# Causal attention and gated MLP layer with normalised residual branches

A Trainium2 kernel in raw Bass, and a series of changes to it. Each change is traced through the code, then its result is given.

Five engine streams run inside one `nc.Block`, ordered only by counting semaphores through `then_inc` and `wait_ge`. In the attention phase the tensor engine works on the scores and weighted sums of batch b while batch b + 1 is transposed, projected and searched for its row maxima, and Vector prepares the statistics of batch b + 2. Scalar evacuates PSUM and takes the exponentials, Pool computes the reciprocal roots and adds the residuals into `x_sb`, and buffers such as `lat_hh[p]` and `o_sb[p]` alternate by batch parity. The MLP phase then runs over `G` groups of 512 tokens with operands split into high and low parts, and the low weight pass is chosen by a flag read at run time. The sync engine loads the inputs and stores each group once `out_ready` reports it.

## The inputs

The reference program's inputs, by name, type and shape:

~~~text
L0_attn_hidden_states: float32 [8, 1024, 128]
L0_attn_W_basis: float32 [64, 128]
L0_attn_W_v: float32 [128, 128]
L0_attn_b_v: float32 [128]
L0_attn_W_o: float32 [128, 128]
L0_attn_b_o: float32 [128]
L0_ffn_w1_w: float32 [512, 128]
L0_ffn_w1_s: float32 [512]
L0_ffn_w2_w: float32 [512, 128]
L0_ffn_w2_s: float32 [512]
L0_ffn_h1_w: float32 [512, 512]
L0_ffn_h1_s: float32 [512]
L0_ffn_h2_w: float32 [512, 512]
L0_ffn_h2_s: float32 [512]
L0_ffn_w3_w: float32 [128, 512]
L0_ffn_w3_s: float32 [128]
~~~

## The kernel

This version passes the check below. Parts that the changes do not touch are left out, as marked.

~~~python
from contextlib import ExitStack
import concourse.bass as bass
from concourse import mybir
F32 = mybir.dt.float32
F32R = mybir.dt.float32r
BF16 = mybir.dt.bfloat16
I32 = mybir.dt.int32
U32 = mybir.dt.uint32
ALU = mybir.AluOpType
ACT = mybir.ActivationFunctionType
AX_X = mybir.AxisListType.X
P = 128
BANK = 512
EPS = 1e-5
NEG = -3.0e38
def layer_kernel(nc, x, w_basis_dup_t, w_v, w_o_t, b_v, b_o, w_mlp_t, s_mlp, s_down, out):
    T = x.shape[1]
    B = x.shape[0]
    C = x.shape[2]
    R = w_basis_dup_t.shape[1] // 2
    HID = w_mlp_t.shape[1]
    KC = HID // P
    NT = T // P
    HALVES = T // BANK
    G = B * T // BANK
    GT = BANK // P
    SCALE = float(R) ** -0.5
# ... lines 28 to 30 left out
    NCH = len(chunks)
# ... lines 32 to 36 left out
    NMX = len(max_chunks)
    W1, W2, WH1, WH2, W3 = 0, 1, 2, 2 + KC, 2 + 2 * KC
    WK = W3 + 1
    W_STEP = 3
    w_late = range(W_STEP * (B // 2 - 1), WK)
    assert w_mlp_t.shape[0] == WK * P and KC * C == HID
    with ExitStack() as ctx:
        def sb(name, shape, dt=F32, scope=ctx):
            return scope.enter_context(nc.sbuf_tensor(name, shape, dt))
        def sem(name):
            return ctx.enter_context(nc.semaphore(name))
# ... lines 48 to 109 left out
        with ExitStack() as one:
            ps = lambda name, shape: one.enter_context(nc.psum_tensor(name, shape, F32))
# ... lines 112 to 115 left out
        with ExitStack() as two:
            ps = lambda name, shape: two.enter_context(nc.psum_tensor(name, shape, F32))
# ... lines 118 to 189 left out
            def __init__(self, eng, semaphore, base):
                self.eng, self.sem, self.value = eng, semaphore, base
            def then(self, ins):
                ins.then_inc(self.sem, 1)
                self.value = self.value + 1
                self.eng.wait_ge(self.sem, self.value)
# ... lines 196 to 205 left out
        AGGREGATE_STEPS = 2
        x_cols, y_cols = slice(0, GT), slice(GT, 2 * GT)
        LN1_STEPS = 2 + AGGREGATE_STEPS
        POST_STEPS = 1 + AGGREGATE_STEPS + 1
        BOTH_STEPS = 1 + AGGREGATE_STEPS
        block = ctx.enter_context(nc.Block())
        @block.sync
        def _(sp):
            xr = x.rearrange("b (t p) c -> b p t c", p=P)
            def load_x(b, b_dram):
                sp.dma_start(x_sb[:, bass.ts(b, NT), :], xr[b_dram]).then_inc(x_loaded, 16)
            load_x(0, 0)
            for dst, src in ((w_basis[:], w_basis_dup_t), (w_v_sb[:], w_v), (w_o_sb[:], w_o_t),
                             (b_v_col[:], b_v), (b_o_bc[:], b_o.to_broadcast([P, C]))):
                sp.dma_start(dst, src).then_inc(w_attn_loaded, 16)
            for b in range(1, B):
                sp.wait_ge(x_loaded, 16 * b)
                load_x(b, b)
                if b == 2:
                    sp.dma_start(w_raw[:], w_mlp_t.rearrange("(k p) n -> p k n", p=P)).then_inc(w_mlp_loaded, 16)
            sp.dma_start(scales[:], s_mlp).then_inc(s_loaded, 16)
            sp.dma_start(s_down_col[:], s_down).then_inc(s_loaded, 16)
            outr = out.rearrange("b (h t p) c -> (b h) p t c", p=P, t=GT)
            with sp.Fori(0, G) as g:
                sp.wait_ge(out_ready, g + 1)
                sp.dma_start(outr[bass.ds(g, 1)].rearrange("g p t c -> (g p) t c"),
                             x_sb[:, bass.ts(g, GT), :]).then_inc(out_stored, 16)
            sp.wait_ge(out_stored, 16 * G)
        @block.gpsimd
        def _(pool):
            st = Steps(pool, pool_step, 0)
            st.then(pool.memset(ident[:], 0.0))
            st.then(pool.affine_select(out=ident[:], in_=ident[:], compare_op=ALU.not_equal, fill=1.0,
                                       base=0, pattern=[[-1, P]], channel_multiplier=1))
            st.then(pool.tensor_copy(ident_bf[:], ident[:]))
            st.then(pool.memset(mask_q[:], 0.0))
            st.then(pool.affine_select(out=mask_q[:], in_=mask_q[:], compare_op=ALU.is_ge, fill=NEG,
# ... lines 243 to 251 left out
            def copy_hm(b, p):
                for h in range(HALVES):
                    s = slice(h * BANK, (h + 1) * BANK)
                    pool.wait_ge(hi_ready, HALVES * b + h + 1)
                    pool.tensor_tensor(lat_hm[p][0:R, s], lat_hh[p][0:R, s].bitcast(F32),
                                       ones[0:R, 0:1].to_broadcast([R, BANK]),
                                       ALU.mult).then_inc(hm_ready, 1)
            def rstd1(b):
                pool.wait_ge(ln1_var, b + 1)
                pool.tensor_tensor(ln_rstd[:], ln_var[:], minus_half[:], ALU.pow).then_inc(ln1_rstd, 1)
            def rstd_post(b):
                pool.wait_ge(post_var, b + 1)
                pool.tensor_tensor(post_rstd[:], post_v[:], minus_half[:], ALU.pow).then_inc(post_ready, 1)
            def add_x1(b):
                pool.wait_ge(o_ln_ready, b + 1)
                xs = x_sb[:, bass.ts(b, NT), :]
                pool.tensor_tensor(xs, xs, o_ln[:], ALU.add).then_inc(x1_ready, 1)
            def rstd_both(n, cols=slice(None)):
                pool.wait_ge(both_var, n + 1)
                pool.tensor_tensor(ln_rstd[:, cols], ln_var[:, cols], minus_half[:, cols],
                                   ALU.pow).then_inc(both_ready, 1)
            def lo_weights(k):
                pool.wait_ge(w_hi_ready, k + 1)
                w = bass.ds(k, 1)
                pool.tensor_tensor(w_lo[:, w], w_raw[:, w], w_hi[:, w].bitcast(F32),
                                   ALU.subtract).then_inc(w_lo_ready, 1)
# ... lines 278 to 280 left out
            copy_hm(0, 0)
            def step(b, p, weights=(), first=False, last=False):
                if not first:
                    rstd_post(b - 1)
                copy_hm(b + 1, 1 - p)
                for k in weights:
                    lo_weights(k)
                if last:
                    rstd_both(0)
                else:
                    rstd1(b + 2)
                if not first:
                    add_x1(b - 1)
            step(0, 0, [0, 1], first=True)
            step(1, 1, [2])
            with pool.Fori(1, B // 2 - 1) as i:
                step(2 * i, 0, [W_STEP * i, W_STEP * i + 1])
                step(2 * i + 1, 1, [W_STEP * i + 2])
            step(B - 2, 0, w_late, last=True)
            rstd_post(B - 2)
            add_x1(B - 2)
            def add_y(g):
                pool.wait_ge(y_ln_ready, g + 1)
                xs = x_sb[:, bass.ts(g, GT), :]
                pool.tensor_tensor(xs, xs, y_ln[:], ALU.add).then_inc(out_ready, 1)
            rstd_both(1, x_cols)
            rstd_post(B - 1)
            add_x1(B - 1)
            rstd_both(2, x_cols)
            with pool.Fori(2, G - 2) as g:
                rstd_both(g + 1)
                add_y(g - 2)
            for g in range(G - 2, G + 2):
                rstd_both(g + 1, y_cols)
                add_y(g - 2)
        @block.scalar
        def _(act):
            def normalise(b, h, halves=1):
                if h == 0:
                    act.wait_ge(ln1_ready, b + 1)
                for t in half_tiles[h]:
                    ins = act.activation(xn[:, t, :], x_sb[:, bass.ds(b * NT + t, 1), :],
                                         ACT.Identity, bias=ln_bias[:, t:t + 1], scale=ln_rstd[:, t:t + 1])
                ins.then_inc(xn_ready, halves)
            def copy_xt(b):
                for h in range(HALVES):
                    act.wait_ge(t_done, HALVES * b + h + 1)
                    act.copy(xt[:, h * BANK:(h + 1) * BANK], ps_prep[:, h, :]).then_inc(xt_ready, 1)
            def round_lat(b, p, h):
                act.wait_ge(lat_done, HALVES * b + h + 1)
                act.copy(lat_hh[p][:, h * BANK:(h + 1) * BANK], ps_prep[:, h, :]).then_inc(hi_ready, 1)
            def exp(b, j):
                for n, (jj, q, width) in enumerate(chunks):
                    if jj == j:
                        act.wait_ge(scores_done, NCH * b + n + 1)
                        at = probs_at[j] + q - j * P
                        act.activation(probs[:, at:at + width], ps_s[:, n % 2, 0:width], ACT.Exp,
                                       scale=SCALE).then_inc(probs_ready, 1)
            def copy_o(b, p, t):
                act.wait_ge(o_done, NT * b + t + 1)
                act.copy(o_sb[p][:, t, :], ps_o[:, t % 2, 0:C + 1]).then_inc(o_ready, 1)
            def copy_max_row(b, p, bank):
                for h in range(HALVES):
                    act.wait_ge(max_row_done, HALVES * b + h + 1)
                    act.mul(lat_hm[p][R:R + 1, h * BANK:(h + 1) * BANK], bank[R:R + 1, h, :],
                            -1.0).then_inc(max_row_ready, 1)
            def hi_weights(k):
                act.wait_ge(w_mlp_loaded, 16)
                w = bass.ds(k, 1)
                act.copy(w_hi[:, w], w_raw[:, w]).then_inc(w_hi_ready, 1)
            def round_xt(g):
                act.wait_ge(t2_done, g + 1)
                act.copy(xt_hi[:, 0, :], ps_t[:].rearrange("p t c -> p (t c)")).then_inc(xt2_hi_ready, 1)
            def step(b, p, first=False, prep=True, norm=True, weights=()):
                if prep and not first:
                    copy_xt(b + 1)
                exp(b, 0)
                if prep and not first:
                    round_lat(b + 1, 1 - p, 0)
                exp(b, 1)
                if prep and not first:
                    round_lat(b + 1, 1 - p, 1)
                exp(b, 2)
                copy_o(b, p, 0)
                exp(b, 3)
                copy_o(b, p, 1)
                if not prep:
                    round_xt(0)
                for k in weights:
                    hi_weights(k)
                copy_o(b, p, 2)
                exp(b, 4)
                copy_o(b, p, 3)
                exp(b, 5)
                if norm:
                    normalise(b + 2, 0)
                copy_o(b, p, 4)
                exp(b, 6)
                if norm:
                    normalise(b + 2, 1)
                if prep:
                    copy_o(b, p, 5)
                exp(b, 7)
                if prep:
                    copy_o(b, p, 6)
                    copy_max_row(b + 1, 1 - p, ps_prep)
                    copy_o(b, p, 7)
            normalise(0, 0, HALVES)
            copy_xt(0)
            round_lat(0, 0, 0)
            round_lat(0, 0, 1)
            normalise(1, 0)
            normalise(1, 1)
            copy_xt(1)
            round_lat(1, 1, 0)
            round_lat(1, 1, 1)
            copy_max_row(0, 0, ps_o)
            step(0, 0, first=True, weights=[0, 1])
            step(1, 1, weights=[2])
            with act.Fori(1, B // 2 - 1) as i:
                step(2 * i, 0, weights=[W_STEP * i, W_STEP * i + 1])
                step(2 * i + 1, 1, weights=[W_STEP * i + 2])
            step(B - 2, 0, norm=False, weights=w_late)
            step(B - 1, 1, prep=False, norm=False)
            def silu(g, c):
                act.wait_ge(g_done, KC * g + c + 1)
                act.activation(gate[:, c % 2, :], ps_g[:, c % 2, :], ACT.Silu,
                               scale=scales[:, 0, c:c + 1]).then_inc(gate_ready, 1)
            def hi_h1(g, c):
                act.wait_ge(gated, KC * g + c + 1)
                act.copy(h1_hi[:, c, :], h1_full[:, c, :]).then_inc(h1_hi_ready, 1)
            def gelu2(g, c):
                act.wait_ge(h2_done, KC * g + c + 1)
                if c >= 2:
                    act.wait_ge(h2_ready, KC * g + c - 1)
                act.activation(h2_full[:, c % 2, :], ps_h[:, c % 2, :], ACT.Gelu,
                               scale=scales[:, 2, c:c + 1]).then_inc(h2_act, 1)
            def hi_h2(g, c):
                act.wait_ge(h2_act, KC * g + c + 1)
                act.copy(h2_hi[:, c, :], h2_full[:, c % 2, :]).then_inc(h2_hi_ready, 1)
            def gelu3(g, c):
                act.wait_ge(h3_done, KC * g + c + 1)
                if c >= 2:
                    act.wait_ge(h3_ready, KC * g + c - 1)
                act.activation(h3_full[:, c % 2, :], ps_h[:, c % 2, :], ACT.Gelu,
                               scale=scales[:, 3, c:c + 1]).then_inc(h3_act, 1)
            def hi_h3(g, c):
                act.wait_ge(h3_act, KC * g + c + 1)
                act.copy(h3_hi[:, c, :], h3_full[:, c % 2, :]).then_inc(h3_hi_ready, 1)
            def scale_y(g):
                act.wait_ge(y_done, g + 1)
                act.activation(yt[:], ps_y[:].rearrange("p t n -> p (t n)"), ACT.Copy,
                               scale=s_down_col[:, 0:1]).then_inc(yt_ready, 1)
            def mlp_step(g, has_t=True, has_3=True, has_y=True, last_o=False):
                silu(g, 0)
                silu(g, 1)
                if last_o:
                    copy_o(B - 1, 1, NT - 3)
                if has_3:
                    hi_h2(g - 1, KC - 1)
                if has_y:
                    scale_y(g - 2)
                hi_h1(g, 0)
                silu(g, 2)
                hi_h1(g, 1)
                silu(g, 3)
                hi_h1(g, 2)
                if last_o:
                    copy_o(B - 1, 1, NT - 2)
                if has_3:
                    gelu3(g - 1, 0)
                hi_h1(g, 3)
                if last_o:
                    copy_o(B - 1, 1, NT - 1)
                if has_3:
                    gelu3(g - 1, 1)
                    hi_h3(g - 1, 0)
                if has_t:
                    round_xt(g + 1)
                if has_3:
                    hi_h3(g - 1, 1)
                    for c in range(2, KC):
                        gelu3(g - 1, c)
                        hi_h3(g - 1, c)
                for c in range(KC):
                    gelu2(g, c)
                    if c < KC - 1:
                        hi_h2(g, c)
            act.wait_ge(s_loaded, 32)
            mlp_step(0, has_3=False, has_y=False, last_o=True)
            mlp_step(1, has_y=False)
            with act.Fori(2, G - 1) as g:
# ... lines 473 to 481 left out
        def _(v):
            def setup():
                v.wait_ge(w_attn_loaded, 80)
                v.tensor_copy(b_v_bc[:], b_v_col[:].to_broadcast([P, P])).then_inc(setup_dve, 1)
                v.wait_ge(setup_pe, 1)
                v.tensor_copy(w_vo[:], ps_prep[:, 0, 0:P]).then_inc(setup_dve, 1)
                v.wait_ge(setup_pe, 2)
                v.tensor_tensor(b_vo_bc[:], ps_prep[:, 1, 0:P], b_o_bc[:], ALU.add).then_inc(setup_dve, 1)
            def ln1_stats(b, half):
                if half == 0:
                    v.wait_ge(x_loaded, 16 * (b + 1))
                for t in half_tiles[half]:
                    ins = v.bn_stats(bn[:, t, :], x_sb[:, bass.ds(b * NT + t, 1), :])
                ins.then_inc(ln1_step, 1)
            def ln1_variance(b):
                v.wait_ge(ln1_step, LN1_STEPS * b + 2)
                aggregate(v, Steps(v, ln1_step, LN1_STEPS * b + 2), bn[:], ln_mean[:], ln_var[:],
                          ln_t[:], EPS).then_inc(ln1_var, 1)
            def ln1_scale(b):
                v.wait_ge(ln1_rstd, b + 1)
                v.scalar_tensor_tensor(out=ln_bias[:], in0=ln_mean[:], scalar=-1.0, in1=ln_rstd[:],
                                       op0=ALU.mult, op1=ALU.mult).then_inc(ln1_ready, 1)
            def lo_lat(b, p):
                for h in range(HALVES):
                    s = slice(h * BANK, (h + 1) * BANK)
                    v.wait_ge(hi_ready, HALVES * b + h + 1)
                    v.tensor_copy(lat_hl[p][0:R, s], lat_hh[p][0:R, s])
                    v.tensor_tensor(lat_hl[p][R:P, s], ps_prep[R:P, h, :],
                                    lat_hh[p][R:P, s].bitcast(F32), ALU.subtract)
                    v.tensor_tensor(lat_l1[p][0:R, s], ps_prep[0:R, h, :],
                                    lat_hh[p][0:R, s].bitcast(F32), ALU.subtract).then_inc(lo_ready, 1)
            def bias_values(b, p, h):
                v.wait_ge(val_done, HALVES * b + h + 1)
                n = BANK // P
                v.tensor_tensor(values[p][:, h * n:(h + 1) * n, 0:C],
                                ps_prep[:, h, :].rearrange("p (t c) -> p t c", c=C),
                                b_vo_bc[:].unsqueeze(1).to_broadcast([P, n, C]),
                                ALU.add).then_inc(val_ready, 1)
            def take_max(b, n):
                t, k, width = max_chunks[n]
                v.wait_ge(max_scores_done, NMX * b + n + 1)
                v.reduce_max(row_max[:, k // BANK, t:t + 1], ps_max[:, n % 2, 0:width],
                             AX_X).then_inc(max_ready, 1)
            def join_max(b):
                v.wait_ge(max_ready, NMX * (b + 1))
                two = slice(BANK // P, NT)
                v.tensor_tensor(row_max[:, 0, two], row_max[:, 0, two], row_max[:, 1, two],
                                ALU.max).then_inc(max_joined, 1)
            def post_stats(b, p, tiles):
                for t in tiles:
                    v.wait_ge(o_ready, NT * b + t + 1)
                    ins = v.bn_stats(post_bn[:, t, :], o_sb[p][:, t, 0:C])
                return ins
            def post_variance(b, p, ins):
                st = Steps(v, post_step, POST_STEPS * b)
                st.then(ins)
                r = o_sb[p][:, :, C]
                v.scalar_tensor_tensor(out=post_r2[:], in0=r, scalar=EPS, in1=r,
                                       op0=ALU.mult, op1=ALU.mult)
                st.then(aggregate(v, st, post_bn[:], post_mean[:], post_v[:], post_t[:], 0.0))
                v.tensor_tensor(post_v[:], post_v[:], post_r2[:], ALU.add).then_inc(post_var, 1)
            def post_normalise(b, p, tiles):
                for t in tiles:
                    ins = v.tensor_scalar(o_ln[:, t, :], o_sb[p][:, t, 0:C], post_mean[:, t:t + 1],
                                          post_rstd[:, t:t + 1], ALU.subtract, ALU.mult)
                if tiles[-1] == NT - 1:
                    ins.then_inc(o_ln_ready, 1)
            def prep_step(b, p, first=False, last=False):
                if last:
                    stats = (x1_stats(0, 0), x1_stats(1, GT))[1]
                else:
                    ln1_stats(b + 2, 0)
                    ln1_stats(b + 2, 1)
                if not first:
                    post_variance(b - 1, 1 - p, post_stats(b - 1, 1 - p, range(NT - 2, NT)))
                lo_lat(b + 1, 1 - p)
                take_max(b + 1, 0)
                take_max(b + 1, 1)
                bias_values(b + 1, 1 - p, 0)
                bias_values(b + 1, 1 - p, 1)
                take_max(b + 1, 2)
                take_max(b + 1, 3)
                if last:
                    both_variance(0, stats)
                else:
                    ln1_variance(b + 2)
                take_max(b + 1, 4)
                if not first:
                    v.wait_ge(post_ready, b)
                    post_normalise(b - 1, 1 - p, half_tiles[0])
                take_max(b + 1, 5)
                if not last:
                    ln1_scale(b + 2)
                take_max(b + 1, 6)
                post_stats(b, p, range(0, 3))
                for n in range(7, 10):
                    take_max(b + 1, n)
                post_stats(b, p, range(3, 5))
                for n in range(10, NMX):
                    take_max(b + 1, n)
                join_max(b + 1)
                if not first:
                    post_normalise(b - 1, 1 - p, half_tiles[1])
                post_stats(b, p, range(5, NT - 2))
            def x1_stats(g, first):
                for t in range(GT):
                    ins = v.bn_stats(bn[:, first + t, :], x_sb[:, bass.ds(g * GT + t, 1), :])
                return ins
            def both_variance(n, ins, cols=slice(None)):
                st = Steps(v, both_step, BOTH_STEPS * n)
                st.then(ins)
                aggregate(v, st, bn[:, cols], ln_mean[:, cols], ln_var[:, cols], ln_t[:, cols],
                          EPS).then_inc(both_var, 1)
            def normalise_x1(g, first=0):
                for t in range(GT):
# ... lines 597 to 601 left out
            def lo_xt(g):
                v.wait_ge(xt2_hi_ready, g + 1)
                v.tensor_tensor(xt_lo[:, 0, :], ps_t[:].rearrange("p t c -> p (t c)"),
                                xt_hi[:, 0, :].bitcast(F32), ALU.subtract).then_inc(xt2_ready, 1)
            def gate_h1(g, c):
                v.wait_ge(gate_ready, KC * g + c + 1)
                v.wait_ge(u_done, KC * g + c + 1)
                v.scalar_tensor_tensor(out=h1_full[:, c, :], in0=ps_u[:, c % 2, :],
                                       scalar=scales[:, 1, c:c + 1], in1=gate[:, c % 2, :],
                                       op0=ALU.mult, op1=ALU.mult).then_inc(gated, 1)
            def lo_h1(g, c):
                v.wait_ge(h1_hi_ready, KC * g + c + 1)
                v.tensor_tensor(h1_lo[:, c, :], h1_full[:, c, :], h1_hi[:, c, :].bitcast(F32),
                                ALU.subtract).then_inc(h1_ready, 1)
            def lo_h2(g, c):
                v.wait_ge(h2_hi_ready, KC * g + c + 1)
                v.tensor_tensor(h2_lo[:, c, :], h2_full[:, c % 2, :], h2_hi[:, c, :].bitcast(F32),
                                ALU.subtract).then_inc(h2_ready, 1)
            def lo_h3(g, c):
                v.wait_ge(h3_hi_ready, KC * g + c + 1)
                v.tensor_tensor(h3_lo[:, c, :], h3_full[:, c % 2, :], h3_hi[:, c, :].bitcast(F32),
                                ALU.subtract).then_inc(h3_ready, 1)
            def y_stats(g):
                v.wait_ge(y_back, g + 1)
                for t in range(GT):
                    ins = v.bn_stats(bn[:, GT + t, :], ps_y[:, t, :])
                return ins
            def normalise_y(g, first=False):
                if not first:
                    v.wait_ge(out_ready, g)
                for t in range(GT):
                    a = GT + t
                    ins = v.tensor_scalar(y_ln[:, t, :], ps_y[:, t, :], ln_mean[:, a:a + 1],
                                          ln_rstd[:, a:a + 1], ALU.subtract, ALU.mult)
                ins.then_inc(y_ln_ready, 1)
            def mlp_step(g, has_x=True, has_t=True, has_3=True, has_y=True, first_y=False,
                         last_post=False, wait_x1=False):
                gate_h1(g, 0)
                gate_h1(g, 1)
                if has_3:
                    lo_h2(g - 1, KC - 1)
                lo_h1(g, 0)
                gate_h1(g, 2)
                lo_h1(g, 1)
                gate_h1(g, 3)
                if has_3 and has_x:
                    if wait_x1:
                        v.wait_ge(x1_ready, B)
                    ins = x1_stats(g + 2, 0)
                lo_h1(g, 2)
                if has_y:
                    ins = y_stats(g - 2)
                if not has_3:
                    lo_h1(g, 3)
                    ins = x1_stats(g + 2, 0)
                cols = slice(None) if has_x and has_y else x_cols if has_x else y_cols
                both_variance(g + 1, ins, cols)
                if has_3:
                    lo_h1(g, 3)
                    lo_h3(g - 1, 0)
                if has_t:
                    lo_xt(g + 1)
                if last_post:
                    post_variance(B - 1, 1, post_stats(B - 1, 1, range(NT)))
                if has_3:
                    lo_h3(g - 1, 1)
                v.wait_ge(both_ready, g + 2)
                if has_y:
                    normalise_y(g - 2, first_y)
                if has_3:
                    lo_h3(g - 1, 2)
                if has_x:
                    normalise_x1(g + 2)
                if has_3:
                    lo_h3(g - 1, 3)
                for c in range(KC - 1):
                    lo_h2(g, c)
                    if last_post and c < 2:
                        if c == 0:
                            v.wait_ge(post_ready, B)
                        post_normalise(B - 1, 1, half_tiles[c])
            ln1_stats(0, 0)
            ln1_stats(0, 1)
            ln1_variance(0)
            setup()
            ln1_scale(0)
            for t in half_tiles[1]:
                ins = v.tensor_scalar(xn[:, t, :], x_sb[:, t, :], ln_mean[:, t:t + 1],
                                      ln_rstd[:, t:t + 1], ALU.subtract, ALU.mult)
            ins.then_inc(xn_dve_ready, 1)
            v.wait_ge(xn_ready, HALVES)
            ln1_stats(1, 0)
            ln1_stats(1, 1)
            ln1_variance(1)
            lo_lat(0, 0)
            for n in range(NMX):
                take_max(0, n)
                if n == 0:
                    ln1_scale(1)
                if n == 3:
                    bias_values(0, 0, 0)
                if n == 4:
                    bias_values(0, 0, 1)
            join_max(0)
            prep_step(0, 0, first=True)
            prep_step(1, 1)
            with v.Fori(1, B // 2 - 1) as i:
                for p in range(2):
                    prep_step(2 * i + p, p)
            prep_step(B - 2, 0, last=True)
            post_variance(B - 2, 0, post_stats(B - 2, 0, range(NT - 2, NT)))
            v.wait_ge(both_ready, 1)
            normalise_x1(0, 0)
            v.wait_ge(w_lo_ready, WK)
            v.tensor_reduce(lo_max[:], w_lo[:].rearrange("p k n -> p (k n)").bitcast(U32),
                            AX_X, ALU.max).then_inc(flag_step, 1)
            v.wait_ge(flag_step, 2)
            v.tensor_scalar(lo_flag[:], ps_prep[0:1, 1, 0:1], 0.0, None,
                            ALU.is_gt).then_inc(flag_step, 1)
            lo_xt(0)
            normalise_x1(1, GT)
            v.wait_ge(post_ready, B - 1)
            post_normalise(B - 2, 0, range(NT))
            v.wait_ge(s_loaded, 32)
            mlp_step(0, has_3=False, has_y=False, last_post=True)
            mlp_step(1, has_y=False)
            mlp_step(2, first_y=True, wait_x1=True)
            with v.Fori(3, G - 2) as g:
                mlp_step(g)
            mlp_step(G - 2, has_x=False)
            mlp_step(G - 1, has_x=False, has_t=False)
            lo_h2(G - 1, KC - 1)
            both_variance(G + 1, y_stats(G - 2), y_cols)
            lo_h3(G - 1, 0)
            lo_h3(G - 1, 1)
            v.wait_ge(both_ready, G + 2)
            normalise_y(G - 2)
            lo_h3(G - 1, 2)
            lo_h3(G - 1, 3)
            both_variance(G + 2, y_stats(G - 1), y_cols)
            v.wait_ge(both_ready, G + 3)
            normalise_y(G - 1)
        @block.tensor
        def _(pe):
            pe.wait_ge(consts_ready, 1)
            pe.wait_ge(w_attn_loaded, 80)
            pe.matmul(ps_prep[:, 0, 0:P], w_v_sb[:], w_o_sb[:], start=True, stop=True).then_inc(setup_pe, 1)
            pe.wait_ge(setup_dve, 1)
            pe.matmul(ps_prep[:, 1, 0:P], b_v_bc[:], w_o_sb[:], start=True, stop=True).then_inc(setup_pe, 1)
            pe.wait_ge(setup_dve, 3)
            def transpose_x(b, h):
                pe.wait_ge(xn_ready, HALVES * b + h + 1)
                for t in half_tiles[h]:
                    c = t * P - h * BANK
                    ins = pe.transpose(ps_prep[:, h, c:c + P], xn[:, t, :], ident[:])
                ins.then_inc(t_done, 1)
            def latents(b, h):
                pe.wait_ge(xt_ready, HALVES * b + h + 1)
                pe.matmul(ps_prep[:, h, :], w_basis[:], xt[:, h * BANK:(h + 1) * BANK],
                          start=True, stop=True).then_inc(lat_done, 1)
            def make_values(b, h):
                pe.wait_ge(lo_ready, HALVES * b + h + 1)
                for t in half_tiles[h]:
                    c = t * P - h * BANK
                    ins = pe.matmul(ps_prep[:, h, c:c + P], xt[:, t * P:(t + 1) * P], w_vo[:],
                                    start=True, stop=True)
                ins.then_inc(val_done, 1)
            def max_scores(b, p, n):
                t, k, width = max_chunks[n]
                if n == 0:
                    pe.wait_ge(lo_ready, HALVES * (b + 1))
                if n >= 2:
                    pe.wait_ge(max_ready, NMX * b + n - 1)
                end = (t + 1) * P
                own = k + width == end
                ins = pe.matmul(ps_max[:, n % 2, 0:width], lat_hh[p][:, t * P:end],
                                lat_hl[p][:, k:k + width], start=True, stop=not own)
                if own:
                    ins = pe.matmul(ps_max[:, n % 2, width - P:width], ident_bf[:], mask_q[:],
                                    start=False, stop=True)
                ins.then_inc(max_scores_done, 1)
            def lay_max(b, bank):
                pe.wait_ge(max_joined, b + 1)
                pe.wait_ge(val_ready, HALVES * (b + 1))
                for t in range(NT):
                    h, c = divmod(t * P, BANK)
                    ins = pe.matmul(bank[R:R + 1, h, c:c + P], row_max[:, 0, t:t + 1], ident[:],
                                    start=True, stop=True)
                    if c + P == BANK:
                        ins.then_inc(max_row_done, 1)
            def scores(b, p, j):
                if j == 0:
                    pe.wait_ge(max_row_ready, HALVES * (b + 1))
                    pe.wait_ge(hm_ready, HALVES * (b + 1))
                for n, (jj, q, width) in enumerate(chunks):
                    if jj != j:
                        continue
                    if n >= 2:
                        pe.wait_ge(probs_ready, NCH * b + n - 1)
                    own = q == j * P
                    k = slice(j * P, (j + 1) * P)
                    pe.matmul(ps_s[:, n % 2, 0:width], lat_hh[p][:, k], lat_hl[p][:, q:q + width],
                              start=True, stop=False)
                    ins = pe.matmul(ps_s[:, n % 2, 0:width], lat_l1[p][:, k], lat_hm[p][:, q:q + width],
                                    start=False, stop=not own)
                    if own:
                        ins = pe.matmul(ps_s[:, n % 2, 0:P], ident_bf[:], mask_k[:], start=False, stop=True)
                    ins.then_inc(scores_done, 1)
            def attend(b, p, t):
                pe.wait_ge(probs_ready, NCH * b + chunks_to[t])
                if t >= 2:
                    pe.wait_ge(o_ready, NT * b + t - 1)
                for j in range(t + 1):
                    at = probs_at[j] + (t - j) * P
                    ins = pe.matmul(ps_o[:, t % 2, 0:C + 1], probs[:, at:at + P], values[p][:, j, :],
                                    start=(j == 0), stop=(j == t))
                ins.then_inc(o_done, 1)
            def prep_step(b, p, first=False):
                def maxima(*ns):
                    for n in ns:
                        max_scores(b + 1, 1 - p, n)
                if not first:
                    pe.wait_ge(max_row_ready, HALVES * (b + 1))
                    transpose_x(b + 1, 0)
                    transpose_x(b + 1, 1)
                scores(b, p, 0)
                if not first:
                    latents(b + 1, 0)
                scores(b, p, 1)
                if not first:
                    latents(b + 1, 1)
                scores(b, p, 2)
                attend(b, p, 0)
                attend(b, p, 1)
                scores(b, p, 3)
                attend(b, p, 2)
                maxima(0, 1)
                make_values(b + 1, 0)
                make_values(b + 1, 1)
                maxima(2, 3)
                scores(b, p, 4)
                maxima(4)
                attend(b, p, 3)
                maxima(5)
                scores(b, p, 5)
                maxima(6)
                attend(b, p, 4)
                maxima(7)
                scores(b, p, 6)
                maxima(8)
                attend(b, p, 5)
                maxima(9, 10)
                scores(b, p, 7)
                maxima(11)
                attend(b, p, 6)
                lay_max(b + 1, ps_prep)
                attend(b, p, 7)
            transpose_x(0, 0)
            pe.wait_ge(xn_dve_ready, 1)
            transpose_x(0, 1)
            latents(0, 0)
            latents(0, 1)
            for n in range(NMX):
                max_scores(0, 0, n)
                if n == 3:
                    make_values(0, 0)
                if n == 4:
                    make_values(0, 1)
                if 6 <= n < 8:
                    pe.wait_ge(val_ready, n - 5)
                    transpose_x(1, n - 6)
                if 8 <= n < 10:
                    latents(1, n - 8)
            lay_max(0, ps_o)
            prep_step(0, 0, first=True)
            prep_step(1, 1)
            with pe.Fori(1, B // 2 - 1) as i:
# ... lines 879 to 881 left out
            def transpose_x1(g):
                pe.wait_ge(xn2_ready, g + 1)
                for t in range(GT):
                    ins = pe.transpose(ps_t[:, t, :], xn2[:, t, :], ident[:])
                ins.then_inc(t2_done, 1)
            last = B - 1
            scores(last, 1, 0)
            scores(last, 1, 1)
            for t in range(NT - 3):
                attend(last, 1, t)
                scores(last, 1, t + 2)
                if t == 1:
                    transpose_x1(0)
                if t == NT - 4:
                    pe.wait_ge(flag_step, 1)
                    pe.matmul(ps_prep[0:1, 1, 0:1], lo_max[:], ones[:, 0:1], start=True,
                              stop=True).then_inc(flag_step, 1)
            scores(last, 1, NT - 1)
            pe.wait_ge(flag_step, 3)
            any_lo = pe.value_load(lo_flag[0:1, 0:1], min_val=0, max_val=1)
            def product(bank, weights, hi, lo, general, ready=None, before=0):
                for k, (chunk, cols) in enumerate(weights):
                    if ready is not None:
                        pe.wait_ge(ready, before + k + 1)
                    passes = [(w_hi, hi), (w_hi, lo)] + ([(w_lo, hi)] if general else [])
                    for n, (w, h) in enumerate(passes):
                        ins = pe.matmul(bank, w[:, chunk, cols], h[:, k, :], start=(k == 0 and n == 0),
                                        stop=(k == len(weights) - 1 and n == len(passes) - 1))
                return ins
            def columns(c):
                return slice(c * P, (c + 1) * P)
            def up(g, c, general):
# ... lines 914 to 918 left out
                product(ps_u[:, c % 2, :], [(W2, columns(c))], xt_hi, xt_lo, general).then_inc(u_done, 1)
            def hidden2(g, general, first=False):
                pe.wait_ge(h1_ready, KC * (g + 1))
                for c in range(KC):
                    if first and c < 2:
                        pe.wait_ge(o_ready, NT * B - 1 + c)
                    if c >= 2:
                        pe.wait_ge(h2_act, KC * g + c - 1)
                    elif not first:
                        pe.wait_ge(h3_act, KC * g + c - 1)
                    product(ps_h[:, c % 2, :], [(WH1 + k, columns(c)) for k in range(KC)], h1_hi, h1_lo,
                            general).then_inc(h2_done, 1)
            def hidden3(g, c, general):
# ... lines 932 to 935 left out
                product(ps_h[:, c % 2, :], [(WH2 + k, columns(c)) for k in range(KC)], h2_hi, h2_lo,
                        general).then_inc(h3_done, 1)
            def down(g, general, first=False):
                if not first:
                    pe.wait_ge(y_ln_ready, g)
                product(ps_y[:].rearrange("p t n -> p (t n)"), [(W3, columns(k)) for k in range(KC)],
                        h3_hi, h3_lo, general, h3_ready, KC * g).then_inc(y_done, 1)
            def transpose_y(g):
                pe.wait_ge(yt_ready, g + 1)
                for t in range(GT):
                    ins = pe.transpose(ps_y[:, t, :], yt[:, t * P:(t + 1) * P], ident[:])
                ins.then_inc(y_back, 1)
            def mlp_step(g, general, has_t=True, has_3=True, has_y=True, first=False):
                if first:
                    pe.wait_ge(probs_ready, NCH * B)
                up(g, 0, general)
                up(g, 1, general)
                if first:
                    attend(last, 1, NT - 3)
                if has_t:
                    transpose_x1(g + 1)
                up(g, 2, general)
                up(g, 3, general)
                if first:
                    attend(last, 1, NT - 2)
                    attend(last, 1, NT - 1)
                if has_y:
                    transpose_y(g - 2)
                if has_3:
                    for c in range(KC):
                        hidden3(g - 1, c, general)
                hidden2(g, general, first)
                if has_3:
                    down(g - 1, general, not has_y)
# ... lines 970 to 985 left out
def kernel(**inputs):
# ... lines 987 to 990 left out
    def a(name):
        return np.asarray(inputs[name])
# ... lines 993 to 1008 left out
    for name, value in in_map.items():
        value = np.ascontiguousarray(value)
        arrays[name + "_dram"] = value
        args.append(nc.dram_tensor(name + "_dram", value.shape, mb.dt.from_np(value.dtype),
                                   kind="ExternalInput").ap())
    x = in_map["x"]
    args.append(nc.dram_tensor("out_dram", x.shape, mb.dt.from_np(x.dtype), kind="ExternalOutput").ap())
# ... lines 1016 to 1019 left out
~~~

## The check

Each version is built for the chip and then run in the instruction-level simulator with its race detector on. The run must end, and the outputs must be finite and agree with the reference within bounds. A version can fail by a data race (a PSUM bank conflict among them), a semaphore race, a deadlock, NaN or inf, wrong values, a read of memory that it has not written, or a refusal by the build. The simulator fills memory that was never written with NaN and refuses most reads of bytes that still belong to an earlier tile.

## Change 1, to the kernel above

~~~diff
--- before.py
+++ after.py
@@ -305,8 +305,8 @@
                 pool.tensor_tensor(xs, xs, y_ln[:], ALU.add).then_inc(out_ready, 1)
             rstd_both(1, x_cols)
             rstd_post(B - 1)
+            rstd_both(2, x_cols)
             add_x1(B - 1)
-            rstd_both(2, x_cols)
             with pool.Fori(2, G - 2) as g:
                 rstd_both(g + 1)
                 add_y(g - 2)
@@ -635,7 +635,7 @@
                                           ln_rstd[:, a:a + 1], ALU.subtract, ALU.mult)
                 ins.then_inc(y_ln_ready, 1)
             def mlp_step(g, has_x=True, has_t=True, has_3=True, has_y=True, first_y=False,
-                         last_post=False, wait_x1=False):
+                         wait_x1=False, post=()):
                 gate_h1(g, 0)
                 gate_h1(g, 1)
                 if has_3:
@@ -661,8 +661,6 @@
                     lo_h3(g - 1, 0)
                 if has_t:
                     lo_xt(g + 1)
-                if last_post:
-                    post_variance(B - 1, 1, post_stats(B - 1, 1, range(NT)))
                 if has_3:
                     lo_h3(g - 1, 1)
                 v.wait_ge(both_ready, g + 2)
@@ -676,10 +674,8 @@
                     lo_h3(g - 1, 3)
                 for c in range(KC - 1):
                     lo_h2(g, c)
-                    if last_post and c < 2:
-                        if c == 0:
-                            v.wait_ge(post_ready, B)
-                        post_normalise(B - 1, 1, half_tiles[c])
+                    if c < len(post):
+                        post[c]()
             ln1_stats(0, 0)
             ln1_stats(0, 1)
             ln1_variance(0)
@@ -723,8 +719,13 @@
             v.wait_ge(post_ready, B - 1)
             post_normalise(B - 2, 0, range(NT))
             v.wait_ge(s_loaded, 32)
-            mlp_step(0, has_3=False, has_y=False, last_post=True)
-            mlp_step(1, has_y=False)
+            last = B - 1
+            mlp_step(0, has_3=False, has_y=False,
+                     post=[lambda: post_stats(last, 1, half_tiles[0]),
+                           lambda: post_variance(last, 1, post_stats(last, 1, half_tiles[1]))])
+            v.wait_ge(post_ready, B)
+            mlp_step(1, has_y=False, post=[lambda: post_normalise(last, 1, half_tiles[0]),
+                                           lambda: post_normalise(last, 1, half_tiles[1])])
             mlp_step(2, first_y=True, wait_x1=True)
             with v.Fori(3, G - 2) as g:
                 mlp_step(g)
@@ -840,20 +841,18 @@
                 make_values(b + 1, 1)
                 maxima(2, 3)
                 scores(b, p, 4)
-                maxima(4)
                 attend(b, p, 3)
-                maxima(5)
+                maxima(4, 5)
+                attend(b, p, 4)
                 scores(b, p, 5)
                 maxima(6)
-                attend(b, p, 4)
-                maxima(7)
                 scores(b, p, 6)
-                maxima(8)
+                maxima(7, 8)
                 attend(b, p, 5)
                 maxima(9, 10)
+                attend(b, p, 6)
+                maxima(11)
                 scores(b, p, 7)
-                maxima(11)
-                attend(b, p, 6)
                 lay_max(b + 1, ps_prep)
                 attend(b, p, 7)
             transpose_x(0, 0)
~~~

This change moves the last batch's `post_stats`, `post_variance` and `post_normalise` into callbacks of `mlp_step(0)` and `mlp_step(1)`, puts `rstd_both(2, x_cols)` ahead of `add_x1(B - 1)`, and reorders `maxima`, `scores` and `attend`. Two things are to be checked: whether Pool's waits on `both_var` and `o_ln_ready` follow the order in which Vector raises them, and whether the new tensor order matches Scalar's `exp` and `copy_o` sequence.

In Vector's `mlp_step(0)`, `both_var` rises to 2, the wait for `both_ready` of 2 follows, and then `post_variance` raises `post_var` to `B`. `v.wait_ge(post_ready, B)` stands ahead of `mlp_step(1)`. In `mlp_step(1)`, `both_var` rises to 3, the wait for `both_ready` of 3 follows, and only then does `post_normalise` raise `o_ln_ready` to `B`. Pool's `rstd_both(1, x_cols)`, `rstd_post(B - 1)`, `rstd_both(2, x_cols)` and `add_x1(B - 1)` wait for 2, `B`, 3 and `B` in that same order. Each handshake closes before the next opens.

`attend(b, p, t)` multiplies `probs` of key tiles 0 to t and, for t of 2 and more, waits for `copy_o` of tile t - 2. Attend 4, behind scores 4, needs `exp(b, 4)` and `copy_o` 2; Scalar runs both ahead of `exp(b, 5)`. Attend 6, behind scores 6, needs `exp(b, 6)` and `copy_o` 4, both ahead of `exp(b, 7)`. Maxima 4 and 5 precede attend 4, so Vector can reach `ln1_scale(b + 2)`, which `normalise(b + 2, 0)` awaits ahead of `copy_o` 4. Maxima 11 needs `take_max` 9, which stands before the `post_stats` of tiles 3 and 4. No circle forms.

Verdict: it passes the check.

Result: the version passed the check.

## Change 2, on top of change 1

~~~diff
--- before.py
+++ after.py
@@ -351,7 +351,7 @@
             def round_xt(g):
                 act.wait_ge(t2_done, g + 1)
                 act.copy(xt_hi[:, 0, :], ps_t[:].rearrange("p t c -> p (t c)")).then_inc(xt2_hi_ready, 1)
-            def step(b, p, first=False, prep=True, norm=True, weights=()):
+            def step(b, p, first=False, reuse=True, prep=True, norm=True, weights=()):
                 if prep and not first:
                     copy_xt(b + 1)
                 exp(b, 0)
@@ -361,6 +361,8 @@
                 if prep and not first:
                     round_lat(b + 1, 1 - p, 1)
                 exp(b, 2)
+                if reuse:
+                    act.wait_ge(o_ln_ready, b - 1)
                 copy_o(b, p, 0)
                 exp(b, 3)
                 copy_o(b, p, 1)
@@ -395,8 +397,8 @@
             round_lat(1, 1, 0)
             round_lat(1, 1, 1)
             copy_max_row(0, 0, ps_o)
-            step(0, 0, first=True, weights=[0, 1])
-            step(1, 1, weights=[2])
+            step(0, 0, first=True, reuse=False, weights=[0, 1])
+            step(1, 1, reuse=False, weights=[2])
             with act.Fori(1, B // 2 - 1) as i:
                 step(2 * i, 0, weights=[W_STEP * i, W_STEP * i + 1])
                 step(2 * i + 1, 1, weights=[W_STEP * i + 2])
@@ -566,13 +568,10 @@
                 else:
                     ln1_variance(b + 2)
                 take_max(b + 1, 4)
-                if not first:
-                    v.wait_ge(post_ready, b)
-                    post_normalise(b - 1, 1 - p, half_tiles[0])
                 take_max(b + 1, 5)
+                take_max(b + 1, 6)
                 if not last:
                     ln1_scale(b + 2)
-                take_max(b + 1, 6)
                 post_stats(b, p, range(0, 3))
                 for n in range(7, 10):
                     take_max(b + 1, n)
@@ -770,6 +769,9 @@
             def max_scores(b, p, n):
                 t, k, width = max_chunks[n]
                 if n == 0:
+                    pe.wait_ge(hi_ready, HALVES * (b + 1))
+                    pe.wait_ge(lo_ready, HALVES * b + 1)
+                if n == 1:
                     pe.wait_ge(lo_ready, HALVES * (b + 1))
                 if n >= 2:
                     pe.wait_ge(max_ready, NMX * b + n - 1)
~~~

This change adds a Scalar wait on `o_ln_ready` before `copy_o(b, p, 0)`, deletes the first `post_normalise` and its `post_ready` wait from `prep_step`, moves `take_max(b + 1, 6)`, and splits the `lo_ready` wait in `max_scores`. Two things are to be checked: whether every `o_ln` tile and the `post_rstd` it uses are current when `o_ln_ready` rises, and whether chunk 0 reads only finished `lat_hl` columns.

`add_x1(b - 1)` reads the whole of `o_ln[:]` once `o_ln_ready` reaches b. In `prep_step` the remaining call is `post_normalise(b - 1, 1 - p, half_tiles[1])`. It writes tiles 4 to 7, and since `tiles[-1] == NT - 1` it raises `o_ln_ready`. The deleted call wrote tiles 0 to 3. The first use comes in `prep_step(1, 1)`: Vector writes four tiles for batch 0, the count becomes 1, and Pool's `add_x1(0)` reads eight, four of them never written. `post_rstd` is current there, because `ln1_scale(3)` waited for `rstd1(3)`, which Pool issues behind `rstd_post(0)`. In `prep_step(B - 2, 0, last=True)` there is no `ln1_scale`, so the lost `post_ready` wait leaves `post_rstd` unordered. That second fault comes later than batch 0's add.

`lo_lat` raises `lo_ready` once per 512 columns. Chunk 0 now follows both halves of `lat_hh` and columns 0 to 511 of `lat_hl`; the chunks after it follow both halves. No tile of `o_ln` passes through these waits, so they cannot supply the missing half, and `add_x1(0)` reads unwritten memory in `o_ln`.

Verdict: it reads memory that it has not written, or goes out of bounds.

Result: the version read memory that it had not written, or went out of bounds.

~~~text
RuntimeError: Attempt to read data for sbuf tensor o_ln (id: 33) accessed memory that's partially uninitialized
~~~

## Change 3, on top of change 1

This one passes the check and is taken as given; a later change starts from it.

~~~diff
--- before.py
+++ after.py
@@ -351,7 +351,7 @@
             def round_xt(g):
                 act.wait_ge(t2_done, g + 1)
                 act.copy(xt_hi[:, 0, :], ps_t[:].rearrange("p t c -> p (t c)")).then_inc(xt2_hi_ready, 1)
-            def step(b, p, first=False, prep=True, norm=True, weights=()):
+            def step(b, p, first=False, reuse=True, prep=True, norm=True, weights=()):
                 if prep and not first:
                     copy_xt(b + 1)
                 exp(b, 0)
@@ -361,6 +361,8 @@
                 if prep and not first:
                     round_lat(b + 1, 1 - p, 1)
                 exp(b, 2)
+                if reuse:
+                    act.wait_ge(o_ln_ready, b - 1)
                 copy_o(b, p, 0)
                 exp(b, 3)
                 copy_o(b, p, 1)
@@ -395,8 +397,8 @@
             round_lat(1, 1, 0)
             round_lat(1, 1, 1)
             copy_max_row(0, 0, ps_o)
-            step(0, 0, first=True, weights=[0, 1])
-            step(1, 1, weights=[2])
+            step(0, 0, first=True, reuse=False, weights=[0, 1])
+            step(1, 1, reuse=False, weights=[2])
             with act.Fori(1, B // 2 - 1) as i:
                 step(2 * i, 0, weights=[W_STEP * i, W_STEP * i + 1])
                 step(2 * i + 1, 1, weights=[W_STEP * i + 2])
@@ -566,13 +568,10 @@
                 else:
                     ln1_variance(b + 2)
                 take_max(b + 1, 4)
-                if not first:
-                    v.wait_ge(post_ready, b)
-                    post_normalise(b - 1, 1 - p, half_tiles[0])
                 take_max(b + 1, 5)
+                take_max(b + 1, 6)
                 if not last:
                     ln1_scale(b + 2)
-                take_max(b + 1, 6)
                 post_stats(b, p, range(0, 3))
                 for n in range(7, 10):
                     take_max(b + 1, n)
@@ -581,7 +580,8 @@
                     take_max(b + 1, n)
                 join_max(b + 1)
                 if not first:
-                    post_normalise(b - 1, 1 - p, half_tiles[1])
+                    v.wait_ge(post_ready, b)
+                    post_normalise(b - 1, 1 - p, range(NT))
                 post_stats(b, p, range(5, NT - 2))
             def x1_stats(g, first):
                 for t in range(GT):
@@ -770,6 +770,9 @@
             def max_scores(b, p, n):
                 t, k, width = max_chunks[n]
                 if n == 0:
+                    pe.wait_ge(hi_ready, HALVES * (b + 1))
+                    pe.wait_ge(lo_ready, HALVES * b + 1)
+                if n == 1:
                     pe.wait_ge(lo_ready, HALVES * (b + 1))
                 if n >= 2:
                     pe.wait_ge(max_ready, NMX * b + n - 1)
~~~

## Change 4, to the kernel above

~~~diff
--- before.py
+++ after.py
@@ -315,13 +315,13 @@
                 add_y(g - 2)
         @block.scalar
         def _(act):
-            def normalise(b, h, halves=1):
+            def normalise(b, h):
                 if h == 0:
                     act.wait_ge(ln1_ready, b + 1)
                 for t in half_tiles[h]:
                     ins = act.activation(xn[:, t, :], x_sb[:, bass.ds(b * NT + t, 1), :],
                                          ACT.Identity, bias=ln_bias[:, t:t + 1], scale=ln_rstd[:, t:t + 1])
-                ins.then_inc(xn_ready, halves)
+                ins.then_inc(xn_ready, 1)
             def copy_xt(b):
                 for h in range(HALVES):
                     act.wait_ge(t_done, HALVES * b + h + 1)
@@ -385,7 +385,7 @@
                     copy_o(b, p, 6)
                     copy_max_row(b + 1, 1 - p, ps_prep)
                     copy_o(b, p, 7)
-            normalise(0, 0, HALVES)
+            normalise(0, 0)
             copy_xt(0)
             round_lat(0, 0, 0)
             round_lat(0, 0, 1)
@@ -688,7 +688,7 @@
             for t in half_tiles[1]:
                 ins = v.tensor_scalar(xn[:, t, :], x_sb[:, t, :], ln_mean[:, t:t + 1],
                                       ln_rstd[:, t:t + 1], ALU.subtract, ALU.mult)
-            ins.then_inc(xn_dve_ready, 1)
+            ins.then_inc(xn_ready, 1)
             v.wait_ge(xn_ready, HALVES)
             ln1_stats(1, 0)
             ln1_stats(1, 1)
@@ -857,7 +857,6 @@
                 lay_max(b + 1, ps_prep)
                 attend(b, p, 7)
             transpose_x(0, 0)
-            pe.wait_ge(xn_dve_ready, 1)
             transpose_x(0, 1)
             latents(0, 0)
             latents(0, 1)
~~~

This change has Scalar's and Vector's normalisations of batch 0's two `xn` halves each add one to `xn_ready`, and drops the `xn_dve_ready` increment and wait. Two things are to be checked: whether `xn_ready` at 1 guarantees that the half read by `transpose_x(0, 0)` is written, and whether `v.wait_ge(xn_ready, HALVES)` still keeps `ln1_variance(1)` from overwriting statistics in use.

`normalise(0, 0)` on Scalar writes half 0 of `xn` and adds 1 to `xn_ready`. Vector's `tensor_scalar` loop writes half 1 and adds 1 to the same semaphore. Both become free to run after `ln1_scale(0)`, on separate queues, and neither waits for the other's half before its increment. A count of 1 therefore says that one half is done, but not which. `transpose_x(0, 0)` waits for `HALVES * 0 + 0 + 1`, that is 1, and reads half 0. If Vector ends first, the tensor engine passes while Scalar is still writing the tiles to be transposed. `transpose_x(0, 1)`, which waits for 2, needs both increments.

`v.wait_ge(xn_ready, HALVES)` needs 2. The next increment, from `normalise(1, 0)`, waits for `ln1_ready` of 2, which Vector raises after this wait, so 2 means that Scalar's half 0 has ended too. Scalar has then finished with `ln_bias` and `ln_rstd` before `ln1_variance(1)` lets them be rewritten, and this place holds.

The fault is the wait of `transpose_x(0, 0)`, which either engine can meet: a semaphore race on `xn_ready`.

Verdict: it fails with a semaphore race.

Result: the version failed with a semaphore race.

~~~text
SemaphoreRace: PE (I-2641) waits for semaphore $116 xn_ready >= 1, which can be met by DVE (I-1283) (incremented it to 1) and also by Activation (I-347) (incremented it to 2): on hardware the wait may pass after either.
~~~

## Change 5, on top of change 3

~~~diff
--- before.py
+++ after.py
@@ -770,9 +770,6 @@
             def max_scores(b, p, n):
                 t, k, width = max_chunks[n]
                 if n == 0:
-                    pe.wait_ge(hi_ready, HALVES * (b + 1))
-                    pe.wait_ge(lo_ready, HALVES * b + 1)
-                if n == 1:
                     pe.wait_ge(lo_ready, HALVES * (b + 1))
                 if n >= 2:
                     pe.wait_ge(max_ready, NMX * b + n - 1)
@@ -844,18 +841,20 @@
                 make_values(b + 1, 1)
                 maxima(2, 3)
                 scores(b, p, 4)
+                maxima(4)
                 attend(b, p, 3)
-                maxima(4, 5)
-                attend(b, p, 4)
+                maxima(5)
                 scores(b, p, 5)
                 maxima(6)
+                attend(b, p, 4)
+                maxima(7)
                 scores(b, p, 6)
-                maxima(7, 8)
+                maxima(8)
                 attend(b, p, 5)
                 maxima(9, 10)
+                scores(b, p, 7)
+                maxima(11)
                 attend(b, p, 6)
-                maxima(11)
-                scores(b, p, 7)
                 lay_max(b + 1, ps_prep)
                 attend(b, p, 7)
             transpose_x(0, 0)
~~~

This change restores the single `lo_ready` wait in `max_scores` and the original order of `maxima`, `scores` and `attend` in the tensor `prep_step`, keeping the merged `post_normalise`. Two things are to be checked: whether each `max_ready` wait can be met given where Vector now places `take_max` and `post_stats`, and whether the restored `attend` and `scores` order fits Scalar's `copy_o` behind its `o_ln_ready` wait.

Chunk n in `max_scores` waits for the `take_max` of chunk n - 2. Vector runs `take_max` 4, 5 and 6 with nothing between them, so maxima 6, 7 and 8 pass. `take_max` 7 stands behind `ln1_scale(b + 2)` and the `post_stats` of tiles 0 to 2. Pool's `rstd1(b + 2)` needs `ln1_var`, raised after `take_max` 3, and the Pool steps before it need `w_hi_ready`, raised ahead of `copy_o` 2. Attend 2 precedes maxima 0, so maxima 9 and 10 pass. Maxima 11 needs `take_max` 9, ahead of the `post_stats` of tiles 3 and 4. Chunk 0 waits for both halves of `lo_ready`, which `lo_lat` raises only behind `hi_ready`, so the dropped `hi_ready` wait is covered.

For b of 2 and more, `copy_o(b, p, 0)` follows an `o_ln_ready` of `b - 1`, raised by `post_normalise(b - 2, p, range(NT))` after `join_max(b)`. `exp(b, 0)` has passed, so `lay_max(b)` and `join_max(b)` are done, and `rstd_post(b - 2)` answers Vector's `post_ready` wait. After that, attend 5 needs `copy_o` 3 and `exp(b, 5)`, and attend 6 needs `copy_o` 4 and `exp(b, 6)`; their scores are already issued. Every wait points backwards.

Verdict: it passes the check.

Result: the version passed the check.
